# A change to a kernel

A Trainium2 kernel in Tile for eight cores. Each change is traced through the code before it is run; then its result is given, and at the end why.

## The inputs

From the reference program:

~~~python
kernel_name = 'mk_macaron_d1_jaxref_r8_36e828'
~~~

The reference program's inputs, by name, type and shape, before any split over the cores:

~~~text
L0_attn_x: bfloat16 [4, 1024, 128]
L0_attn_W_qkv: bfloat16 [128, 128]
L0_attn_W_o: bfloat16 [128, 128]
L0_ffn_ln_g: bfloat16 [128]
L0_ffn_ln_b: bfloat16 [128]
L0_ffn_router_w: bfloat16 [128, 8]
L0_ffn_eg: bfloat16 [8, 128]
L0_ffn_eb: bfloat16 [8, 128]
L0_ffn_W1: bfloat16 [8, 128, 512]
L0_ffn_b1: bfloat16 [8, 512]
L0_ffn_W2: bfloat16 [8, 128, 512]
L0_ffn_b2: bfloat16 [8, 512]
L0_ffn_Wo: bfloat16 [8, 512, 128]
L0_ffn_bo: bfloat16 [8, 128]
~~~

## The kernel

This version passes the check below.

~~~python
import concourse.bass as bass
import concourse.tile as tile
from concourse import mybir
from concourse.dve_ops import TENSOR_ADD_SAT, TENSOR_MUL_SAT
from concourse.libnrt import (
    PhysicalAddress,
    get_dma_mask_from_physical,
    logical_to_physical_core_id,
)
from concourse.kernels.custom_comms.operand import DstId, remote_transfer
A = mybir.ActivationFunctionType
OP = mybir.AluOpType
F32 = mybir.dt.float32
F32R = mybir.dt.float32r
BF = mybir.dt.bfloat16
F16 = mybir.dt.float16
EPS = 1e-5
NE = 8
G8 = [list(range(8))]
ISQ = 1.0 / 8.0**0.5
def input_shard_spec():
    return {
        "L0_attn_x": (("core_a", "core_b"), "hbm", None),
        "L0_attn_W_qkv": ("hbm", None),
    }
def send(tc, cc, sem, target, src, slot, neng, only=None):
    for arm in tc.SwitchCoreId([mybir.EngineType.Pool], n=512):
        rank = arm.logical % 8
        tgt = target(rank)
        if tgt is None:
            continue
        dst = logical_to_physical_core_id(arm.logical - rank + tgt, arm.node_id_4, trn_type="TRN2")
        pa = PhysicalAddress.from_phys(dst)
        mask = get_dma_mask_from_physical(arm.pa.phys, dst)
        engines = [e for e in range(16) if mask >> e & 1]
        engines = engines[(rank * neng) % len(engines):][:neng] if neng < len(engines) else engines
        cc.remote_dma_fused(
            [
                remote_transfer(
                    dst_ids=[DstId(rid=pa.rid, pnc=pa.pnc)],
                    dma_engine_mask=sum(1 << e for e in engines),
                    remote_sem=sem.sem,
                    src=src,
                    dst=slot(rank),
                )
            ]
        )
def kernel(tc, ins, outs):
    nc = tc.nc
    x_in, w_qkv, w_o = ins["L0_attn_x"], ins["L0_attn_W_qkv"], ins["L0_attn_W_o"]
    g_in, b_in, r_in = ins["L0_ffn_ln_g"], ins["L0_ffn_ln_b"], ins["L0_ffn_router_w"]
    eg_in, eb_in = ins["L0_ffn_eg"], ins["L0_ffn_eb"]
    w1_in, b1_in, w2_in, b2_in = ins["L0_ffn_W1"], ins["L0_ffn_b1"], ins["L0_ffn_W2"], ins["L0_ffn_b2"]
    wo_in, bo_in = ins["L0_ffn_Wo"], ins["L0_ffn_bo"]
    out = outs[0]
    with tc.sbuf_pool(name="const", bufs=1) as cp:
        def ct(shape, dt, name):
            return cp.tile(shape, dt, name=name)
        xb = ct([128, 4, 128], BF, "xb")
        nc.sync.dma_start(out=xb[:], in_=x_in[0].rearrange("(p c) d -> p c d", c=4))
        gb = ct([128, 2, 128], BF, "gb")
        nc.scalar.dma_start(out=gb[:, 0, :], in_=g_in[:].partition_broadcast(128))
        nc.scalar.dma_start(out=gb[:, 1, :], in_=b_in[:].partition_broadcast(128))
        stage = ct([88, 128], BF, "stage")
        nc.sync.dma_start(out=stage[64:72, :], in_=eg_in[:, :])
        nc.sync.dma_start(out=stage[72:80, :], in_=eb_in[:, :])
        nc.scalar.dma_start(out=stage[32:64, :], in_=b2_in.rearrange("e (c h) -> (e c) h", h=128))
        nc.sync.dma_start(out=stage[0:32, :], in_=b1_in.rearrange("e (c h) -> (e c) h", h=128))
        rt = ct([128, NE], BF, "rt")
        nc.scalar.dma_start(out=rt[:], in_=r_in[:, :])
        nc.sync.dma_start(out=stage[80:88, :], in_=bo_in[:, :])
        b1row = ct([128, NE * 4, 128], BF, "b1row")
        nc.vector.memset(b1row[:], 0.0)
        nc.scalar.dma_start(out=b1row[0:1], in_=b1_in.rearrange("(o e) (c h) -> o (e c) h", o=1, h=128))
        mhalf = ct([128, 4], F32, "mhalf")
        nc.vector.memset(mhalf[:], -0.5)
        warm = ct([128, 1], F32, "warm")
        nc.vector.memset(warm[:], 0.0)
        nc.scalar.activation(warm[:], warm[:], A.Silu)
        ident = ct([128, 128], F32, "ident")
        nc.vector.memset(ident[:], 0.0)
        nc.gpsimd.affine_select(out=ident[:], in_=ident[:], compare_op=OP.not_equal, fill=1.0, base=0, pattern=[[-1, 128]], channel_multiplier=1)
        identb = ct([128, 128], BF, "identb")
        nc.vector.tensor_copy(identb[:], ident[:])
        identh = ct([128, 128], F16, "identh")
        nc.vector.tensor_copy(identh[:], ident[:])
        identr = ct([128, 128], F32R, "identr")
        nc.vector.tensor_copy(identr[:], ident[:])
        ones = ct([128, 512], BF, "ones")
        nc.vector.memset(ones[:], 1.0)
        lim = ct([128, 2], F32, "lim")
        nc.vector.memset(lim[:, 0:1], 1e4)
        nc.vector.memset(lim[:, 1:2], -1e4)
        hmask = ct([128, 2], F32, "hmask")
        nc.vector.memset(hmask[:], 0.0)
        for k in range(4):
            nc.vector.memset(hmask[32 * k : 32 * k + 32, k % 2 : k % 2 + 1], 1.0)
        neg20 = ct([128, 1], F32, "neg20")
        nc.vector.memset(neg20[:], -20.0)
        gbf = ct([128, 2, 128], F32, "gbf")
        nc.vector.tensor_copy(gbf[:], gb[:])
        rtf = ct([128, NE], F32, "rtf")
        nc.vector.tensor_copy(rtf[:], rt[:])
        x0 = ct([128, 4, 128], F32, "x0")
        nc.vector.tensor_copy(x0[:], xb[:])
        b2c = ct([128, 32], F32, "b2c")
        b2r = ct([128, 32], F32, "b2r")
        ege = ct([128, 24], F32, "ege")
        gdram = {t: nc.dram_tensor("gates" + t, [NE, 4, 128], F32) for t in "12"}
        with tc.psum_pool(name="ps0", bufs=1) as pp:
            st = pp.tile([128, 88], BF, name="st")
            nc.tensor.transpose(st[:], stage[:], identb[0:88, 0:88])
            nc.vector.tensor_copy(ege[:], st[:, 64:88])
            nc.vector.tensor_copy(b2r[:], st[:, 32:64])
            nc.vector.tensor_scalar(b2c[:], st[:, 32:64], 20.0, None, op0=OP.add)
        def stats(wp, src, tag):
            mv = wp.tile([128, 4, 2], F32, name="mv" + tag)
            for c in range(4):
                bs = wp.tile([128, 6], F32, name=f"bs{c}")
                nc.vector.bn_stats(bs[:], src[:, c, :])
                nc.vector.bn_aggr(mv[:, c, :], bs[:])
            return mv
        def rstd(wp, mv, s1, s2, tag):
            v = wp.tile([128, 4], F32, name="v" + tag)
            nc.vector.tensor_scalar(v[:], mv[:, :, 1], s1, s2, op0=OP.mult, op1=OP.add)
            r = wp.tile([128, 4], F32, name="r" + tag)
            nc.gpsimd.tensor_tensor(r[:], v[:], mhalf[:], op=OP.pow)
            return r
        def normalize(dst, src, mv, r):
            for c in range(4):
                nc.vector.tensor_scalar(dst[:, c, :], src[:, c, :], mv[:, c, 0:1], r[:, c : c + 1], op0=OP.subtract, op1=OP.mult)
        def load_weights(lo, hi):
            for e in range(lo, hi):
                nc.gpsimd.dma_start(out=w2[:, e, :], in_=w2_in[e])
                nc.gpsimd.dma_start(out=w1[:, e, :], in_=w1_in[e])
                nc.gpsimd.dma_start(out=wo[:, e], in_=wo_in[e].rearrange("(c h) d -> h c d", h=128))
        def ffn(xsrc, acc, tag):
            with tc.sbuf_pool(name="f" + tag, bufs=1) as wp, tc.sbuf_pool(name="fw" + tag, bufs=3) as hp, tc.sbuf_pool(name="fy" + tag, bufs=4) as yp_:
                xeT = [wp.tile([128, 512], F32R, name=f"xe{e}") for e in range(NE)]
                G = wp.tile([128, NE, 512], F32, name="G")
                accT = wp.tile([128, 512], F32, name="accT")
                if tag == "1":
                    load_weights(0, 1)
                with tc.psum_pool(name="pr" + tag, bufs=1) as pp:
                    mv = stats(wp, xsrc, "a")
                    r = rstd(wp, mv, 1.0 + EPS, EPS * EPS, "a")
                    xf = wp.tile([128, 4, 128], F32, name="xf")
                    xc = wp.tile([128, 4, 128], F32, name="xc")
                    for c in range(4):
                        nc.vector.scalar_tensor_tensor(xc[:, c, :], xsrc[:, c, :], mv[:, c, 0:1], gbf[:, 0, :], op0=OP.subtract, op1=OP.mult)
                    for c in range(4):
                        nc.vector.scalar_tensor_tensor(xf[:, c, :], xc[:, c, :], r[:, c : c + 1], gbf[:, 1, :], op0=OP.mult, op1=OP.add)
                    mv2 = stats(wp, xf, "b")
                    r2 = rstd(wp, mv2, 1.0, EPS, "b")
                    if tag == "1":
                        load_weights(1, NE)
                    z = wp.tile([128, 4, 128], F32, name="z")
                    normalize(z, xf, mv2, r2)
                    zps = pp.tile([128, 512], F32, name="zps")
                    xps = pp.tile([128, 512], F32, name="xps")
                    for c in range(4):
                        nc.tensor.transpose(xps[:, c * 128 : c * 128 + 128], xf[:, c, :], ident[:])
                    for c in range(4):
                        nc.tensor.transpose(zps[:, c * 128 : c * 128 + 128], z[:, c, :], ident[:])
                    nc.vector.tensor_scalar(xeT[0][:], zps[:], ege[:, 0:1], ege[:, 8:9], op0=OP.mult, op1=OP.add)
                    xT = wp.tile([128, 4, 128], F32, name="xT")
                    nc.scalar.copy(xT[:], xps[:].rearrange("p (c t) -> p c t", c=4))
                    zT = wp.tile([128, 512], F32, name="zT")
                    nc.scalar.copy(zT[:], zps[:])
                    for e in range(1, NE):
                        nc.gpsimd.tensor_scalar(xeT[e][:], zT[:], ege[:, e : e + 1], ege[:, 8 + e : 9 + e], op0=OP.mult, op1=OP.add)
                    lps = pp.tile([128, 4, NE], F32, name="lps")
                    for c in range(4):
                        nc.tensor.matmul(lps[:, c, :], xT[:, c, :], rtf[:], start=True, stop=True)
                    lg = wp.tile([128, 4, NE], F32, name="lg")
                    nc.vector.tensor_copy(lg[:], lps[:])
                    top = wp.tile([128, 4, 8], F32, name="top")
                    for c in range(4):
                        nc.vector.max(top[:, c, :], lg[:, c, :])
                    d = wp.tile([128, 4], F32, name="d")
                    nc.vector.tensor_tensor(d[:], top[:, :, 0], top[:, :, 1], op=OP.subtract)
                    t = wp.tile([128, 4, 1], F32, name="t")
                    nc.scalar.activation(t[:, :, 0], d[:], A.Tanh, scale=0.5)
                    g2 = wp.tile([128, 4, 1], F32, name="g2")
                    nc.vector.tensor_scalar(g2[:], t[:], -0.25, 0.25, op0=OP.mult, op1=OP.add)
                    t2 = wp.tile([128, 4, 1], F32, name="t2")
                    nc.vector.tensor_scalar(t2[:], t[:], 0.5, None, op0=OP.mult)
                    a1 = wp.tile([128, 4, NE], F32, name="a1")
                    nc.vector.tensor_tensor(a1[:], lg[:], top[:, :, 1:2].to_broadcast([128, 4, NE]), op=OP.is_ge)
                    nc.vector.tensor_tensor(a1[:], a1[:], g2[:].to_broadcast([128, 4, NE]), op=OP.mult)
                    gate = wp.tile([128, NE, 4], F32, name="gate")
                    gv = gate[:].rearrange("p e c -> p c e")
                    nc.vector.tensor_tensor(gv, lg[:], top[:, :, 0:1].to_broadcast([128, 4, NE]), op=OP.is_ge)
                    nc.vector.tensor_tensor(gv, gv, t2[:].to_broadcast([128, 4, NE]), op=OP.mult)
                    nc.vector.tensor_tensor(gv, gv, a1[:], op=OP.add)
                    gT = pp.tile([32, 128], F32, name="gT")
                    nc.tensor.transpose(gT[:], gate[:].rearrange("p e c -> p (e c)"), ident[:])
                    gS = wp.tile([32, 128], F32, name="gS")
                    nc.vector.tensor_copy(gS[:], gT[:])
                    nc.sync.dma_start(out=gdram[tag].rearrange("e c p -> (e c) p"), in_=gS[:])
                    for e in range(NE):
                        nc.sync.dma_start(out=G[:, e], in_=gdram[tag][e].rearrange("c p -> (c p)").partition_broadcast(128))
                with tc.psum_pool(name="ph" + tag, bufs=3) as pp, tc.psum_pool(name="py" + tag, bufs=2) as py:
                    for e in range(NE):
                        hs = []
                        for j in range(2):
                            p2 = pp.tile([128, 2, 512], F32, name="ph")
                            p1 = pp.tile([128, 2, 512], F32, name="ph")
                            for k in range(2):
                                c = 2 * j + k
                                nc.tensor.matmul(p2[:, k, :], w2[:, e, c * 128 : c * 128 + 128], xeT[e][:], start=True, stop=True)
                            for k in range(2):
                                c = 2 * j + k
                                nc.tensor.matmul(p1[:, k, :], b1row[:, e * 4 + c, :], ones[:], start=True, stop=False)
                                nc.tensor.matmul(p1[:, k, :], w1[:, e, c * 128 : c * 128 + 128], xeT[e][:], start=False, stop=True)
                            u = hp.tile([128, 2, 512], F32, name="u")
                            s = hp.tile([128, 2, 512], F32, name="s")
                            h = hp.tile([128, 2, 512], F32R, name="h")
                            i = e * 4 + 2 * j
                            if False:
                                nc.vector.custom_op(TENSOR_ADD_SAT, out=u[:], in0=p2[:], in1=b2r[:, i : i + 2].unsqueeze(2).to_broadcast([128, 2, 512]), s0=20.0, s1=-20.0)
                                nc.scalar.activation(s[:], u[:], A.Silu)
                                nc.vector.custom_op(TENSOR_MUL_SAT, out=h[:], in0=s[:], in1=p1[:], s0=1e4, s1=-1e4)
                            else:
                                for k in range(2):
                                    nc.scalar.activation(u[:, k, :], p2[:, k, :], A.Relu, bias=b2c[:, i + k : i + k + 1])
                                nc.scalar.activation(s[:], u[:], A.Silu, bias=neg20[:])
                                v = hp.tile([128, 2, 512], F32, name="v")
                                nc.vector.scalar_tensor_tensor(v[:], s[:], 20.0, p1[:], op0=OP.min, op1=OP.mult)
                                nc.vector.tensor_scalar(h[:], v[:], 1e4, -1e4, op0=OP.min, op1=OP.max)
                            hs.append(h)
                        yp = py.tile([128, 512], F32, name="yp")
                        for c in range(4):
                            nc.tensor.matmul(yp[:], wo[:, e, c, :], hs[c // 2][:, c % 2, :], start=(c == 0), stop=(c == 3))
                        yc = yp_.tile([128, 512], F32, name="yc")
                        nc.vector.custom_op(TENSOR_ADD_SAT, out=yc[:], in0=yp[:], in1=ege[:, 16 + e : 17 + e].to_broadcast([128, 512]), s0=1e4, s1=-1e4)
                        eng = nc.vector if e == NE - 1 else nc.gpsimd
                        dst = accT if e == 0 else yc
                        eng.tensor_tensor(dst[:], yc[:], G[:, e], op=OP.mult)
                        if e:
                            eng.tensor_tensor(accT[:], accT[:], yc[:], op=OP.add)
                    xp = py.tile([128, 4, 128], F32, name="yp")
                    for c in range(4):
                        nc.tensor.transpose(xp[:, c, :], accT[:, c * 128 : c * 128 + 128], ident[:])
                    for c in range(4):
                        nc.vector.tensor_tensor(acc[:, c, :], xp[:, c, :], xsrc[:, c, :], op=OP.add)
        w1 = ct([128, NE, 512], F32R, "w1")
        w2 = ct([128, NE, 512], F32R, "w2")
        wo = ct([128, NE, 4, 128], F32R, "wo")
        every = ct([128, 8, 512], BF, "every")
        x1 = ct([128, 4, 128], F32, "x1")
        ffn(x0, x1, "1")
        wq = ct([64, 128], BF, "wq")
        nc.sync.dma_start(out=wq[:], in_=w_qkv[:, :])
        half = nc.sync.partition_id() % 2
        wot = ct([128, 2, 64], BF, "wot")
        nc.sync.dma_start(out=wot[:, 0, :], in_=w_o[:, bass.ds(half * 64, 64)])
        nc.sync.dma_start(out=wot[:, 1, :], in_=w_o[:, bass.ds(64 - half * 64, 64)])
        nc.gpsimd.memset(every[:], 0.0)
        x2 = ct([128, 4, 128], F32, "x2")
        wqT = ct([128, 64], BF, "wqT")
        wqp = ct([128, 2, 4, 32], BF, "wqp")
        wotT = ct([128, 128], BF, "wotT")
        nc.vector.memset(wqp[:], 0.0)
        with tc.psum_pool(name="psw", bufs=1) as pp:
            t1 = pp.tile([128, 64], BF, name="t1")
            nc.tensor.transpose(t1[:], wq[:], identb[0:64, 0:64])
            nc.vector.tensor_copy(wqT[:], t1[:])
            nc.vector.tensor_copy(wqp[:, :, :, 0:8].rearrange("p g k f -> p (g k) f"), wqT[:].rearrange("p (h f) -> p h f", f=8))
            t2 = pp.tile([128, 128], BF, name="t2")
            nc.tensor.transpose(t2[:], wot[:].rearrange("p a f -> p (a f)"), identb[:])
            nc.vector.tensor_copy(wotT[:], t2[:])
        with tc.sbuf_pool(name="att", bufs=1) as ap, tc.sbuf_pool(name="ep", bufs=1) as ep, tc.sbuf_pool(name="fin", bufs=2) as fp:
            mv = stats(ap, x1, "q")
            r = rstd(ap, mv, 1.0, EPS, "q")
            n1 = ap.tile([128, 4, 128], F16, name="n1")
            normalize(n1, x1, mv, r)
            nc.scalar.activation(warm[:], x1[:, 0, 0:1], A.Exp, scale=0.0)
            nT = ap.tile([128, 512], F16, name="nT")
            nTo = ap.tile([128, 512], F16, name="nTo")
            with tc.psum_pool(name="pn", bufs=1) as pp:
                nps = pp.tile([128, 512], F16, name="nps")
                for c in range(4):
                    nc.tensor.transpose(nps[:, c * 128 : c * 128 + 128], n1[:, c, :], identh[:])
                nc.vector.tensor_copy(nT[:], nps[:])
            with tc.collective(replica_groups=G8, shared_outs=[nTo[:]], sems=1, alternate_barrier_sems=True) as cc:
                send(tc, cc, cc.sems[0], lambda r: r ^ 1, nT[:], lambda r: nTo[:], 16)
                cc.wait_inc(cc.sems[0], 16, acquire=[nTo[:]])
            qT = [[ap.tile([128, 512], F16, name=f"qT{g}{hf}") for hf in range(2)] for g in range(2)]
            qz = [[ap.tile([128, 2, 512], F16, name=f"qz{g}{hf}") for hf in range(2)] for g in range(2)]
            va = [ap.tile([128, 4, 8, 32], F16, name=f"va{hf}") for hf in range(2)]
            at = ap.tile([128, 2, 4, 64], F16, name="at")
            ato = ap.tile([128, 4, 64], F16, name="ato")
            nc.gpsimd.memset(va[0][:], 1.0)
            nc.gpsimd.memset(va[1][:], 1.0)
            with tc.psum_pool(name="pS", bufs=2) as pS, tc.psum_pool(name="pT", bufs=1) as pT, tc.psum_pool(name="pO", bufs=1) as pO:
                def project_q(hf, nt, g):
                    qp = pT.tile([128, 2, 512], F32, name="T")
                    nc.tensor.matmul(qp[:, 0], wqp[:, g].rearrange("p k f -> p (k f)"), nt[:], start=True, stop=True)
                    nc.vector.tensor_copy(qT[g][hf][:], qp[:, 0])
                    nc.scalar.activation(qz[g][hf][:, 0, :], qp[:, 0], A.Copy, scale=hmask[:, 0:1])
                    nc.vector.tensor_scalar(qz[g][hf][:, 1, :], qT[g][hf][:], hmask[:, 1:2], None, op0=OP.mult)
                def project_v(hf, nt):
                    vpt = pT.tile([128, 2, 512], F32, name="T")
                    vp = vpt[:, 0, 0:256].rearrange("p (c f) -> p c f", c=4)
                    for c in range(4):
                        nc.tensor.matmul(vp[:, c, :], nt[:, c * 128 : c * 128 + 128], wqT[:], start=True, stop=True)
                    nc.vector.tensor_copy(va[hf][:, :, :, 0:8], vp[:].rearrange("p c (h f) -> p c h f", f=8))
                def unit(g, E, i, lo, hi, kp):
                    hj = lo // 512
                    S = pS.tile([128, 2, 512], F32, name="S")
                    for k in range(2):
                        nc.tensor.matmul(
                            S[:, k, 0 : hi - lo],
                            qz[g][i // 4][64 * k : 64 * k + 64, kp, 128 * (i % 4) : 128 * (i % 4) + 128],
                            qT[g][hj][64 * k : 64 * k + 64, lo - 512 * hj : hi - 512 * hj],
                            start=True,
                            stop=True,
                            tile_position=(64 * k, 0),
                        )
                    nc.scalar.activation(E[i // 2][hj][:, i % 2, kp::2, lo - 512 * hj : hi - 512 * hj], S[:, :, 0 : hi - lo], A.Exp, scale=ISQ)
                def flip(E, i, jp):
                    js = [jj for jj in (2 * jp, 2 * jp + 1) if jj > i]
                    if not js:
                        return
                    T = pT.tile([128, 2, 16, 64], BF, name="T")
                    nb = 4 * len(js)
                    for b in range(nb):
                        jj, k = js[b // 4], b % 4
                        for r in range(2):
                            nc.tensor.transpose(
                                T[:, r, b, :],
                                E[i // 2][jj // 4][64 * r : 64 * r + 64, i % 2, k, 128 * (jj % 4) : 128 * (jj % 4) + 128],
                                identb[64 * r : 64 * r + 64, 64 * r : 64 * r + 64],
                                tile_position=(64 * r, 0),
                            )
                    p0 = js[0] % 2
                    nc.vector.tensor_copy(
                        E[jp][i // 4][:, p0:2, :, 128 * (i % 4) : 128 * (i % 4) + 128].rearrange("p j k (r q) -> p (j k) r q", r=2),
                        T[:, :, 0:nb, :].rearrange("p r b q -> p b r q"),
                    )
                def av(g, E, O, i, nh, first, last):
                    for k in range(4):
                        nc.tensor.matmul(
                            O[32 * k : 32 * k + 32, :],
                            va[i // 4][:, i % 4, 4 * g + k, :],
                            E[i // 2][nh][:, i % 2, k, :],
                            start=first,
                            stop=last,
                            tile_position=(0, 32 * k),
                            skip_group_check=True,
                        )
                def finish1(g, O):
                    Os = fp.tile([128, 512], F32, name="Os")
                    nc.vector.tensor_copy(Os[:], O[:])
                    return Os
                def finish2(g, Os, nh):
                    D = pT.tile([128, 8, 4, 32], F32, name="T")
                    for c in range(4):
                        nc.tensor.transpose(D[:, c].rearrange("p k f -> p (k f)"), Os[:, 128 * c : 128 * c + 128], ident[:])
                    rc = fp.tile([128, 4, 4, 1], F32, name="rc")
                    nc.vector.reciprocal(rc[:], D[:, 0:4, :, 8:9])
                    nc.vector.tensor_tensor(
                        at[:, nh, :, 32 * g : 32 * g + 32].rearrange("p c (k f) -> p c k f", f=8),
                        D[:, 0:4, :, 0:8],
                        rc[:].to_broadcast([128, 4, 4, 8]),
                        op=OP.mult,
                    )
                HI = range(4, 8)
                TA = [(i, 128 * i, 512) for i in range(4)]
                TB = [(i, 512, 1024) for i in range(4)]
                TC = [(i, 128 * i, 1024) for i in range(4, 8)]
                Es, Os_ = {}, {}
                def tiles(g):
                    if g not in Es:
                        Es[g] = [[ep.tile([128, 2, 4, 512], BF, name=f"E{i}_{h}") for h in range(2)] for i in range(4)]
                        Os_[g] = [None, None]
                    return Es[g]
                def do_av(g, i, nh, first, last):
                    if first:
                        Os_[g][nh] = pO.tile([128, 512], F32, name=f"O{nh}")
                    av(g, Es[g], Os_[g][nh], i, nh, first, last)
                    if last:
                        Os_[g][nh] = finish1(g, Os_[g][nh])
                def do_f2(g, nh):
                    finish2(g, Os_[g][nh], nh)
                    if (g, nh) == (1, 1):
                        with tc.collective(replica_groups=G8, shared_outs=[ato[:]], sems=1, alternate_barrier_sems=True) as cc:
                            send(tc, cc, cc.sems[0], lambda r: r ^ 1, at[:, 1].rearrange("p c f -> p (c f)"), lambda r: ato[:].rearrange("p c f -> p (c f)"), 16)
                            cc.wait_inc(cc.sems[0], 16, acquire=[ato[:]])
                order = [(0, s, "A") for s in TA] + [(0, s, "B") for s in TB] + [(0, s, "C") for s in TC]
                order += [(1, s, "B") for s in TB] + [(1, s, "C") for s in TC] + [(1, s, "A") for s in TA]
                left = {(g, nh): 8 for g in range(2) for nh in range(2)}
                avq, f2q = [], []
                def push(n, g, i, nh):
                    k = left[g, nh]
                    left[g, nh] -= 1
                    avq.append((n, g, i, nh, k == 8, k == 1))
                def avstep(n, m):
                    while m and avq and avq[0][0] <= n:
                        _, g, i, nh, first, last = avq.pop(0)
                        do_av(g, i, nh, first, last)
                        if last:
                            f2q.append((n + 1, g, nh))
                        m -= 1
                def f2step(n):
                    while f2q and f2q[0][0] <= n:
                        do_f2(*f2q.pop(0)[1:])
                late = []
                def strip(n, g, i, lo, hi, kind):
                    E = tiles(g)
                    fl = [(E, i, jp) for jp in range(lo // 256, hi // 256) if 2 * jp + 1 > i]
                    unit(g, E, i, lo, hi, 0)
                    while late:
                        flip(*late.pop(0))
                    avstep(n, 2)
                    unit(g, E, i, lo, hi, 1)
                    return fl
                with tc.manual_schedule(engines={mybir.EngineType.PE}):
                    project_q(0, nT, 0)
                    flips = []
                    for n, (g, (i, lo, hi), kind) in enumerate(order):
                        if n == 1:
                            project_v(0, nT)
                        if n == 2:
                            project_q(0, nT, 1)
                        if n == 4:
                            project_q(1, nTo, 0)
                        if n == 5:
                            project_v(1, nTo)
                        if n == 7:
                            project_q(1, nTo, 1)
                        nxt = strip(n, g, i, lo, hi, kind)
                        if flips:
                            flip(*flips.pop(0))
                            late += flips
                        flips = nxt
                        f2step(n)
                        if len(avq) > 4:
                            avstep(n, 1)
                        push(n + 1, g, i, 0 if kind == "A" else 1)
                        if kind == "B" and i == 3:
                            for m in HI:
                                push(n + 3, g, m, 0)
                    n = len(order)
                    for f in late + flips:
                        flip(*f)
                    avstep(n + 9, 99)
                    f2step(n + 99)
            with tc.psum_pool(name="pz", bufs=1) as pp:
                af = ap.tile([128, 4, 128], F16, name="af")
                nc.vector.tensor_copy(af[:, :, 64:128], ato[:])
                nc.vector.tensor_copy(af[:, :, 0:64], at[:, 0])
                aps = pp.tile([128, 4, 128], F16, name="aps")
                for c in range(4):
                    nc.tensor.transpose(aps[:, c, :], af[:, c, :], identh[:])
                aT = ap.tile([128, 4, 128], F16, name="aT")
                nc.vector.tensor_copy(aT[:], aps[:])
                for c in range(4):
                    op = pp.tile([128, 128], F32, name=f"op{c}")
                    nc.tensor.matmul(op[:], aT[:, c, :], wotT[:], start=True, stop=True)
                    nc.vector.tensor_tensor(x2[:, c, :], op[:], x1[:, c, :], op=OP.add)
                nc.scalar.activation(warm[:], x2[:, 0, 0:1], A.Silu)
        res = ct([128, 4, 128], BF, "res")
        ffn(x2, res, "2")
        with tc.collective(replica_groups=G8, shared_outs=[every[:]], sems=1, alternate_barrier_sems=True) as cc:
            sem = cc.sems[0]
            for arm in tc.SwitchCoreId([mybir.EngineType.Pool], n=512):
                rank = arm.logical % 8
                dst = logical_to_physical_core_id(arm.logical - rank, arm.node_id_4, trn_type="TRN2")
                pa = PhysicalAddress.from_phys(dst)
                mask = get_dma_mask_from_physical(arm.pa.phys, dst)
                engines = [e for e in range(16) if mask >> e & 1][:8]
                cc.remote_dma_fused(
                    [
                        remote_transfer(
                            dst_ids=[DstId(rid=pa.rid, pnc=pa.pnc)],
                            dma_engine_mask=sum(1 << e for e in engines),
                            remote_sem=sem.sem,
                            src=res[:].rearrange("p c d -> p (c d)"),
                            dst=every[:, rank, :],
                        )
                    ]
                )
                if rank == 0:
                    cc.wait_inc(sem, 64, acquire=[every[:]])
        nc.sync.dma_start(out=out.rearrange("b (h p c) d -> p (b h) (c d)", h=2, p=128), in_=every[:])
~~~

## The check

Each version is built for the chip and then run in the instruction-level simulator with its race detector on. The run must end, and the outputs must be finite and agree with the reference within bounds. A version can fail by a data race, a semaphore race, a deadlock, NaN or inf, wrong values, a read of memory that it has not written, or a refusal by the build. The simulator fills memory that was never written with NaN and refuses most reads of bytes that still belong to an earlier tile. Tile gives a tile its slot at its first write; tiles of one tag take their slots in the order in which the code first writes them, while other ready work may be reordered; a deadlock over slots is found when the kernel is built. The race detector takes semaphore waits and drains, with what follows from them, as order. Queue order serves between TensorE's matmuls and transposes, except in the row-tile case below; on another engine it does not order a compute instruction's write after an earlier compute instruction's read, whatever the distance. It also counts as data races, when nothing orders them, two engines on one PSUM bank and 32-partition quadrant, reads included; two matmuls from different row tiles of one tiling mode into one bank and quadrant; and two Pool instructions in which different Q7 cores both read or both write the same 16 partitions, the cores being counted from each operand's start partition. A wait on an engine's compute instruction covers its earlier compute instructions. Most reads of SBUF or PSUM bytes last written under another tensor's name are refused, padding included.

## Change 1, to the kernel above

~~~diff
--- before.py
+++ after.py
@@ -295,14 +295,16 @@
             nc.gpsimd.memset(va[1][:], 1.0)
             with tc.psum_pool(name="pS", bufs=2) as pS, tc.psum_pool(name="pT", bufs=1) as pT, tc.psum_pool(name="pO", bufs=1) as pO:
                 def project_q(hf, nt, g):
-                    qp = pT.tile([128, 2, 512], F32, name="T")
-                    nc.tensor.matmul(qp[:, 0], wqp[:, g].rearrange("p k f -> p (k f)"), nt[:], start=True, stop=True)
-                    nc.vector.tensor_copy(qT[g][hf][:], qp[:, 0])
-                    nc.scalar.activation(qz[g][hf][:, 0, :], qp[:, 0], A.Copy, scale=hmask[:, 0:1])
+                    qp = pO.tile([128, 512], F32, name="O0")
+                    nc.tensor.matmul(qp[:], wqp[:, g].rearrange("p k f -> p (k f)"), nt[:], start=True, stop=True)
+                    nc.vector.tensor_copy(qT[g][hf][:], qp[:])
+                    if (hf, g) == (0, 0):
+                        nc.scalar.activation(qz[g][hf][:, 0, :], qp[:], A.Copy, scale=hmask[:, 0:1])
+                    else:
+                        nc.vector.tensor_scalar(qz[g][hf][:, 0, :], qT[g][hf][:], hmask[:, 0:1], None, op0=OP.mult)
                     nc.vector.tensor_scalar(qz[g][hf][:, 1, :], qT[g][hf][:], hmask[:, 1:2], None, op0=OP.mult)
                 def project_v(hf, nt):
-                    vpt = pT.tile([128, 2, 512], F32, name="T")
-                    vp = vpt[:, 0, 0:256].rearrange("p (c f) -> p c f", c=4)
+                    vp = pO.tile([128, 4, 64], F32, name="O1")
                     for c in range(4):
                         nc.tensor.matmul(vp[:, c, :], nt[:, c * 128 : c * 128 + 128], wqT[:], start=True, stop=True)
                     nc.vector.tensor_copy(va[hf][:, :, :, 0:8], vp[:].rearrange("p c (h f) -> p c h f", f=8))
@@ -319,26 +321,25 @@
                             tile_position=(64 * k, 0),
                         )
                     nc.scalar.activation(E[i // 2][hj][:, i % 2, kp::2, lo - 512 * hj : hi - 512 * hj], S[:, :, 0 : hi - lo], A.Exp, scale=ISQ)
-                def flip(E, i, jp):
-                    js = [jj for jj in (2 * jp, 2 * jp + 1) if jj > i]
-                    if not js:
-                        return
+                def flip(E, i, hj):
+                    js = [jj for jj in range(4 * hj, 4 * hj + 4) if jj > i]
                     T = pT.tile([128, 2, 16, 64], BF, name="T")
-                    nb = 4 * len(js)
-                    for b in range(nb):
+                    for b in range(4 * len(js)):
                         jj, k = js[b // 4], b % 4
                         for r in range(2):
                             nc.tensor.transpose(
                                 T[:, r, b, :],
-                                E[i // 2][jj // 4][64 * r : 64 * r + 64, i % 2, k, 128 * (jj % 4) : 128 * (jj % 4) + 128],
+                                E[i // 2][hj][64 * r : 64 * r + 64, i % 2, k, 128 * (jj % 4) : 128 * (jj % 4) + 128],
                                 identb[64 * r : 64 * r + 64, 64 * r : 64 * r + 64],
                                 tile_position=(64 * r, 0),
                             )
-                    p0 = js[0] % 2
-                    nc.vector.tensor_copy(
-                        E[jp][i // 4][:, p0:2, :, 128 * (i % 4) : 128 * (i % 4) + 128].rearrange("p j k (r q) -> p (j k) r q", r=2),
-                        T[:, :, 0:nb, :].rearrange("p r b q -> p b r q"),
-                    )
+                    for jp in sorted({jj // 2 for jj in js}):
+                        sub = [jj for jj in js if jj // 2 == jp]
+                        b0, nb, p0 = 4 * js.index(sub[0]), 4 * len(sub), sub[0] % 2
+                        nc.vector.tensor_copy(
+                            E[jp][i // 4][:, p0:2, :, 128 * (i % 4) : 128 * (i % 4) + 128].rearrange("p j k (r q) -> p (j k) r q", r=2),
+                            T[:, :, b0 : b0 + nb, :].rearrange("p r b q -> p b r q"),
+                        )
                 def av(g, E, O, i, nh, first, last):
                     for k in range(4):
                         nc.tensor.matmul(
@@ -369,7 +370,7 @@
                 HI = range(4, 8)
                 TA = [(i, 128 * i, 512) for i in range(4)]
                 TB = [(i, 512, 1024) for i in range(4)]
-                TC = [(i, 128 * i, 1024) for i in range(4, 8)]
+                TC = [(i, 128 * i, 1024) for i in HI]
                 Es, Os_ = {}, {}
                 def tiles(g):
                     if g not in Es:
@@ -406,44 +407,30 @@
                 def f2step(n):
                     while f2q and f2q[0][0] <= n:
                         do_f2(*f2q.pop(0)[1:])
-                late = []
-                def strip(n, g, i, lo, hi, kind):
-                    E = tiles(g)
-                    fl = [(E, i, jp) for jp in range(lo // 256, hi // 256) if 2 * jp + 1 > i]
-                    unit(g, E, i, lo, hi, 0)
-                    while late:
-                        flip(*late.pop(0))
-                    avstep(n, 2)
-                    unit(g, E, i, lo, hi, 1)
-                    return fl
+                proj = {0: (project_v, 0, nT), 1: (project_q, 1, nTo, 0), 2: (project_v, 1, nTo), 3: (project_q, 0, nT, 1), 4: (project_q, 1, nTo, 1)}
                 with tc.manual_schedule(engines={mybir.EngineType.PE}):
                     project_q(0, nT, 0)
                     flips = []
                     for n, (g, (i, lo, hi), kind) in enumerate(order):
-                        if n == 1:
-                            project_v(0, nT)
-                        if n == 2:
-                            project_q(0, nT, 1)
-                        if n == 4:
-                            project_q(1, nTo, 0)
-                        if n == 5:
-                            project_v(1, nTo)
-                        if n == 7:
-                            project_q(1, nTo, 1)
-                        nxt = strip(n, g, i, lo, hi, kind)
-                        if flips:
+                        E = tiles(g)
+                        unit(g, E, i, lo, hi, 0)
+                        avstep(n, 2)
+                        unit(g, E, i, lo, hi, 1)
+                        while flips:
                             flip(*flips.pop(0))
-                            late += flips
-                        flips = nxt
+                        if n in proj:
+                            proj[n][0](*proj[n][1:])
+                        if hi // 128 > i + 1:
+                            flips.append((E, i, lo // 512))
                         f2step(n)
                         if len(avq) > 4:
                             avstep(n, 1)
-                        push(n + 1, g, i, 0 if kind == "A" else 1)
+                        push(max(n + 1, 5), g, i, 0 if kind == "A" else 1)
                         if kind == "B" and i == 3:
                             for m in HI:
-                                push(n + 3, g, m, 0)
+                                push(n + 2, g, m, 0)
                     n = len(order)
-                    for f in late + flips:
+                    for f in flips:
                         flip(*f)
                     avstep(n + 9, 99)
                     f2step(n + 99)
~~~

### Trace

1. Hunks in diff order.
 - `project_q` moves from `pT` tag "T" to `pO` tag "O0", shape [128,512] F32. Outside (0,0), `qz[..][:, 0, :]` is now made on VectorE from `qT`.
 - `project_v` moves to `pO` tag "O1", shape [128,4,64] F32.
 - `flip` now takes a half `hj` and fills one T tile with up to 16 blocks. One copy per `jp` follows.
 - `TC` uses `HI` (same range).
 - `strip` and `late` go. The projections move to trips 0 to 4 through `proj`, flips run one trip later after both units, and the `push` thresholds become `max(n + 1, 5)` and `n + 2`.

2. PSUM space. S is 2x512x4 = 4096 B, two banks, times two bufs: 4 banks. T is 2x16x64x2 = 4096 B: 2 banks. O0 is 2048 B and O1 at most 2048 B: 2 banks. The total is 8 of 8 banks. Are "O0" in `project_q` and `name=f"O{nh}"` in `do_av` one tag? The old `qp`, `vpt`, `T` and `D` shared `name="T"` in a pool of one buffer, and four separate slots would not have fitted, so the name is the tag.

3. `project_q` operands. `qp[:]` is 512 fp32, one bank, which is legal for one matmul. For (0,0), VectorE and ScalarE both read the bank, but Tile keeps two engines on one bank of a tensor apart. For the others only VectorE reads it; `qz[..,0,:]` then reads `qT`, written just above on the same engine through a tracked dependency. The operand form (F16 in, F32 [128,1] scalar) equals the retained `hmask[:, 1:2]` line. The mask is 0 or 1, so rounding to F16 first gives the same number.

4. `project_v`. Four start/stop matmuls write disjoint 64-column ranges of one bank. `start` clears bits and not data, as the Trainium skill says under PSUM, and nothing accumulates, so all 256 columns survive. The copy reads exactly those.

5. Can a projection collide with an O accumulator?
 - O0 first writes: before the loop, n=1, n=3, n=4 (after flips). O1 first writes: n=0, n=2.
 - Pushes at n=0..3 carry threshold 5, so `avstep(4,2)` pops nothing.
 - The first `do_av` is at n=5, after the last projection. Each earlier tile is released by VectorE copies (and, for (0,0), the ScalarE copy) that do not depend on later TensorE work.

6. Are projections ready when read?
 - n=0..3 (g=0, A) need `qT[0][0]`, `qz[0][0]`: before the loop.
 - n=4 (B, lo=512) reads `qT[0][1]`: written at n=1.
 - n=8 reads `qz[0][1]`: n=1.
 - n=12 (g=1, B) reads `qz[1][0]` (n=3) and `qT[1][1]` (n=4).
 - `va[0]` comes at n=0, `va[1]` at n=2; the first av is n=5.
 - TensorE now blocks on `nTo` at n=1, but the exchange needs no TensorE work after `nT` on any core, so no cycle forms.

7. `flip` indices.
 - i=0, hj=0: js=[1,2,3], 12 blocks. jp=0: sub=[1], b0=0, nb=4, p0=1. jp=1: sub=[2,3], b0=4, nb=8, p0=0.
 - i=0, hj=1: js=[4..7], 16 blocks, filling T exactly; b0=0 and 8.
 - i=4, hj=1: js=[5,6,7]; jp=2 with p0=1, jp=3 with b0=4.
 - i=6: js=[7], jp=3, p0=1.
 - Shapes on both sides are [128, nb, 2, 64], and every read block was transposed. Empty js is kept out by `if hi // 128 > i + 1`: i=3 with hi=512 gives 4 > 4, false; i=7 gives 8 > 8, false.
 - Row tile r writes `T[:, r]`, 2048 B per r, so the two row tiles stay in separate banks.

8. The av queue for g=0.
 - After n=4: A0..A3, B0, all threshold 5.
 - n=5 pops A0,A1; n=6 A2,A3; n=7 B0,B1, then pushes B3(8) and H4..H7(9).
 - n=8 pops B2,B3 and runs the flip of B3. n=9 pops H4,H5; n=10 H6,H7 (H7 is last for (0,0)); n=11 C4,C5; n=12 C6,C7 (last for (0,1)).
 - H4 reads `E[2][0]` with blocks from i=0..3; their flips ran at n=5..8. C5 at n=11 needs the flip of C4, run at n=9. C7 at n=12 needs the flip of C6, run at n=11. All are in place.
 - `len(avq) > 4` is never true at its test: it is 4 at most at n=4 and n=8.

9. E slots have one buffer per tag; can a g=1 write wait on a g=0 read issued later on TensorE?
 - E0_1: first g=1 write n=12; last old reads n=7 (B0,B1) and flips n=5,6.
 - E2_0 and E3_0: first written by the flip at n=13; old reads n=9, n=10.
 - E1_1: n=14 against n=8.
 - E2_1: n=16 against av n=11 and flips n=9, n=10.
 - E3_1: flip of C4 at n=17 against n=12.
 - E0_0: n=20 against n=5; E1_0: flip at n=21 against n=6.
 Every old read precedes the write that needs the slot, so no deadlock over slots arises.

10. g=1 queue.
 - n=13 pops B0 (new O1; the old one was copied by `finish1` at n=12), n=14 B1, n=15 B2, n=16 B3.
 - n=17 pops H4,H5 (new O0), after the flip of B3 at n=16; n=18 H6,H7; n=19 C4,C5; n=20 C6,C7, last for (1,1). The flip of C6 ran at n=19.
 - n=22 A0's successor: A0 pops at n=21, A1 at n=22 after the flip of A0 at n=21, A2 at n=23 after the flip of A1 at n=22, A3 after the loop, following the flip of A2 at n=23.
 - Eight calls per (g, nh), so `first` and `last` fall correctly.

11. `finish2` and the exchange. `do_f2` runs at n=11, 13, 21 and the end, with at most two `Os` live in a two-buffer pool. D shares T; its transposes wait for the flip's VectorE copies. (1,1) at n=21 sends `at[:, 1]`, whose g=0 half was written at n=13. (1,0) writes only `at[:, 0]` afterwards.

12. O accumulation bits. av starts per column tile at `tile_position=(0, 32 * k)`, one quadrant each, so each `start` clears only its own quadrant. Bits left by the projections in the same bank are cleared by `start=first`. `finish1` reads all 128 partitions by 512 columns, and all are written since `va` has 32 filled columns.

13. Weighing. No place yields a fault. The riskiest new access is the sharing of O0/O1 between projections and accumulators; `push(max(n + 1, 5), ...)` with `proj` ending at key 4 closes it. The next risk is the H rows at `n + 2`, closed by `while flips` draining at n+1. The forecast is a pass.

Verdict before the run: it passes the check (chance of passing: 88 in 100).

### Result

The version passed the check.

## Why change 1 passed

A near version deadlocked:

~~~text
concourse.bass_interp.DeadlockException: Deadlock detected!
Tile O0_1364 (needed by I-1365, InstMatmult from kernel.py::299) is waiting for a slot of tag 'O0' (without tag= or offset=, a tile's tag is its name) of pool 'pO' (bufs=1); all of that tag's slots are held by O0_1328.
If the tiles on a line above must be live at the same time, raise bufs= for their tag or give some of them another tag.
Core 0, ins I-1366, InstTensorCopy from kernel.py::300 deadlocked waiting for instruction I-1365, InstMatmult from kernel.py::299 to complete in instruction I-1366
[cut]
~~~

From that version to this one:

~~~diff
--- before.py
+++ after.py
@@ -426,5 +426,5 @@
                         if len(avq) > 4:
                             avstep(n, 1)
-                        push(n + 1, g, i, 0 if kind == "A" else 1)
+                        push(max(n + 1, 5), g, i, 0 if kind == "A" else 1)
                         if kind == "B" and i == 3:
                             for m in HI:
~~~

The place most easily broken is the single buffer of tags "O0" and "O1" in pool `pO`, now shared by `project_q`, `project_v` and the accumulators of `do_av`. An accumulator keeps its slot from its first `av` until `finish1` reads it.

`push(max(n + 1, 5), ...)` keeps the two uses apart. `proj` ends at key 4, and `avstep(4, 2)` finds only thresholds of 5, so the first `do_av` comes at n=5, after every projection. Each projection tile is read out by copies that wait for no later TensorE work.

With `push(n + 1, ...)`, strip A0 gets threshold 1. At n=1 `avstep` then opens the (0, 0) accumulator on O0, before `proj[1]` calls `project_q(1, nTo, 0)`. That call's matmul needs O0, while the accumulator would end only with H7, several trips later on the same TensorE order.

The message says this: O0_1364, needed by I-1365, waits for the slot of 'O0' (bufs=1) held by O0_1328. O0_1328 is that accumulator: the only O0 tile written before it is that of `project_q(0, nT, 0)`, whose copies free the slot without later TensorE work, and only the threshold differs between the versions. The deciding rule, that a tile without tag= or offset= has its name as tag and `bufs=1` gives that tag one slot, comes from the message.

On a chip. No chip run of this version is shown, and a pass in the simulator leaves that open.

The trace in hindsight. The forecast was right. Step 5 decided it: projections write O0 before the loop and at n=1, 3 and 4, O1 at n=0 and 2, and `avstep(4,2)` pops nothing. Step 13 names the very line whose absence deadlocks the near version. Recounting the queue confirms that (0, 0) ends at n=10, (0, 1) at n=12, (1, 1) at n=20 and (1, 0) after the loop.

Step 2 inferred that a tile's name is its tag; the message now states it. The pass also settles the E-slot order of step 9, at the build, and, for the simulator, the flip indices of step 7.

To carry over. When short-lived projection tiles are moved onto a one-buffer tag that a long accumulation also uses, run the queue thresholds by hand and check that the last short tile is written and read out before the accumulator's first write.
